# A change to a kernel

A Trainium2 kernel in raw Bass. Each change is traced through the code before it is run; then its result is given, and at the end why.

## The inputs

From the reference program:

~~~python
kernel_name = 'mk_seq_postln_d1_jaxref_r8_02c4b4'
_drawn_inputs = setup_inputs
def setup_inputs(seed: int=0):
    np.random.seed(seed)
    _w = jnp.asarray
    def _L0_attn_setup():
        import jax, jax.numpy as jnp
        import numpy as np
        DIM = 128
        HEADS = 16
        DIM_HEAD = DIM // HEADS
        LATENT = DIM // 4
        SCALE = DIM_HEAD ** (-0.5)
        key = jax.random.key(seed)
        ks = jax.random.split(key, 8)
        B, S = (2, 256)
        init = lambda k, shape, fan_in: jax.random.normal(k, shape, jnp.float32) * fan_in ** (-0.5)
        return {'x': jax.random.normal(ks[0], (B, S, DIM), jnp.float32), 'Wq': init(ks[1], (DIM, DIM), DIM), 'bq': jnp.zeros((DIM,), jnp.float32), 'Wl': init(ks[2], (DIM, LATENT), DIM), 'bl': jnp.zeros((LATENT,), jnp.float32), 'Wk': init(ks[3], (LATENT, DIM), LATENT), 'bk': jnp.zeros((DIM,), jnp.float32), 'Wv': init(ks[4], (LATENT, DIM), LATENT), 'bv': jnp.zeros((DIM,), jnp.float32), 'Wo': init(ks[5], (DIM, DIM), DIM), 'bo': jnp.zeros((DIM,), jnp.float32)}
    _L0_attn_in = _L0_attn_setup()
    def _L0_ffn_setup():
        import jax, jax.numpy as jnp
        import numpy as np
        B, L, H, E, FF, C = (4, 256, 128, 8, 512, 2)
        key = jax.random.key(seed)
        ks = jax.random.split(key, 6)
        s = 0.02
        return {'x': jax.random.normal(ks[0], (B, L, H), dtype=jnp.float32), 'Wg': jax.random.normal(ks[1], (H, E), dtype=jnp.float32) * s, 'W1': jax.random.normal(ks[2], (E, H, FF), dtype=jnp.float32) * s, 'b1': jnp.zeros((E, FF), dtype=jnp.float32), 'W2': jax.random.normal(ks[3], (E, FF, H), dtype=jnp.float32) * s, 'b2': jnp.zeros((E, H), dtype=jnp.float32)}
    _L0_ffn_in = _L0_ffn_setup()
    _d = {'L0_attn_x': _L0_attn_in['x'], 'L0_attn_Wq': _L0_attn_in['Wq'], 'L0_attn_bq': _L0_attn_in['bq'], 'L0_attn_Wl': _L0_attn_in['Wl'], 'L0_attn_bl': _L0_attn_in['bl'], 'L0_attn_Wk': _L0_attn_in['Wk'], 'L0_attn_bk': _L0_attn_in['bk'], 'L0_attn_Wv': _L0_attn_in['Wv'], 'L0_attn_bv': _L0_attn_in['bv'], 'L0_attn_Wo': _L0_attn_in['Wo'], 'L0_attn_bo': _L0_attn_in['bo'], 'L0_ffn_Wg': _L0_ffn_in['Wg'], 'L0_ffn_W1': _L0_ffn_in['W1'], 'L0_ffn_b1': _L0_ffn_in['b1'], 'L0_ffn_W2': _L0_ffn_in['W2'], 'L0_ffn_b2': _L0_ffn_in['b2']}
    _x0 = _d['L0_attn_x']
    _d['L0_attn_x'] = jax.random.normal(jax.random.fold_in(jax.random.key(seed), 1), (16, 256, 128), dtype=_x0.dtype)
    del _x0
    return _d
def setup_inputs(seed=0):
    import zlib
    import numpy as np
    out = dict(_drawn_inputs(seed))
    spreads = {'L0_attn_bq': (0.0, 0.436),
     'L0_attn_bl': (0.0, 0.1),
     'L0_attn_bk': (0.0, 0.8),
     'L0_attn_bv': (0.0, 0.1),
     'L0_attn_bo': (0.0, 0.1),
     'L0_ffn_b1': (0.0, 0.427),
     'L0_ffn_b2': (0.0, 0.1)}
    factors = {}
    for name, (base, spread) in spreads.items():
        noise = np.random.default_rng([zlib.crc32(name.encode()), seed]).standard_normal(out[name].shape)
        drawn = base * np.exp(spread * noise) if base else spread * noise
        out[name] = jnp.asarray(drawn.astype(out[name].dtype))
    for name, factor in factors.items():
        out[name] = (out[name] * factor).astype(out[name].dtype)
    return out
~~~

## The kernel

This version passes the check below. Parts that the changes do not touch are left out, as marked.

~~~python
from contextlib import ExitStack
import concourse.bass as bass
from concourse import mybir
P = 128
ALU = mybir.AluOpType
ACT = mybir.ActivationFunctionType
AX = mybir.AxisListType.X
F32 = mybir.dt.float32
F32R = mybir.dt.float32r
BF16 = mybir.dt.bfloat16
F16 = mybir.dt.float16
I32 = mybir.dt.int32
U32 = mybir.dt.uint32
BATCHES, SEQ, D = 16, 256, 128
HEADS, DH, LATENT = 16, 8, 32
EXPERTS, FF = 8, 512
TOKENS = BATCHES * SEQ
CAPACITY = TOKENS * 2 // EXPERTS
TILES = TOKENS // P
PAIRS = BATCHES // 2
NPART = TILES * EXPERTS
SCALE = DH ** -0.5
EPS = 1e-5
NR = NG = 4
TERMS = 3
GATED = D + EXPERTS
CHUNKS = CAPACITY // P
SEARCH_STEPS = 12
FBLK = FF // P
HOT_PARTS = 8
ID_BASE = TOKENS // 2
PREP_AT = {0: "xT", 1: "q", 2: "latent", 4: "k", 12: "v"}
MAX_AT = {3: "max3", 7: "max0", 9: "max1", 13: "max2"}
TAIL_AT = {5: "norm0", 6: "norm1", 8: "oT", 10: "y", 14: "xcT", 15: "logits"}
BANK = {"xT": 0, "latent": 0, "q": 1, "k": 0, "v": 1, "max3": 1, "max0": 1, "max1": 1, "max2": 0,
        "norm0": 1, "norm1": 0, "oT": 0, "y": 0, "xcT": 1, "logits": 0}
READS = {"latent": "xT", "q": "xT", "k": "latent", "v": "latent", "oT": "norm0", "y": "oT", "logits": "xcT"}
FIRST_BANK = [k % 3 for k in range(HEADS - 1)] + [1]
FIRST_AGO = [next(a for a in range(1, 5) if FIRST_BANK[(k - a) % HEADS] == FIRST_BANK[k]) for k in range(HEADS)]
def half_jobs(prep, this, nxt, tail):
    jobs = {}
    if prep:
        jobs.update(PREP_AT)
    jobs.update({s: j for s, j in MAX_AT.items() if (this if j == "max3" else nxt)})
    if tail:
        jobs.update(TAIL_AT)
    return sorted(jobs.items())
def uses(jobs):
    return [sum(BANK[j] == bank for j in jobs) for bank in range(2)]
PROLOGUE = list(PREP_AT.values()) + ["max0", "max1", "max2"]
FIRST = [half_jobs(True, True, True, False), half_jobs(False, True, True, True)]
MIDDLE = [half_jobs(True, True, True, True), half_jobs(False, True, True, True)]
LAST = [half_jobs(False, True, True, True), half_jobs(False, True, False, True)]
N_FIRST, N_MIDDLE, N_LAST = (uses([j for h in body for _, j in h]) for body in (FIRST, MIDDLE, LAST))
BASE_FIRST = uses(PROLOGUE)
BASE_MIDDLE = [b + n for b, n in zip(BASE_FIRST, N_FIRST)]
BASE_LAST = [b + (PAIRS - 2) * n for b, n in zip(BASE_MIDDLE, N_MIDDLE)]
BASE_END = [b + n for b, n in zip(BASE_LAST, N_LAST)]
def numbers(jobs, base):
    base, out = list(base), {}
    for job in jobs:
        out[job] = base[BANK[job]]
        base[BANK[job]] = base[BANK[job]] + 1
    return out
class Half:
    def __init__(self, n, side, first=False, last=False):
        self.n, self.side, self.b = n, side, 2 * n + side
# ... lines 68 to 74 left out
        before = uses([j for _, j in body[0]]) if side else [0, 0]
        self.side_0 = numbers([j for _, j in body[0]], base)
        self.uses = numbers([j for _, j in body[side]], [b + k for b, k in zip(base, before)])
        self.jobs = dict(body[side])
        self.after = (side + 1) % 2
        self.after_pair = n + side
def passed(engine, waits):
    engine.sem_inc(waits, 1)
def run_pairs(engine, body, last_pairs=1):
    for side in range(2):
        body(Half(0, side, first=True))
    with engine.Fori(1, PAIRS - last_pairs) as n:
        for side in range(2):
            body(Half(n, side))
    for n in range(PAIRS - last_pairs, PAIRS):
        for side in range(2):
            body(Half(n, side, last=(n == PAIRS - 1)))
def post_ln_layer(nc, x, Wq, bq, Wl, bl, Wk, bk, Wv, bv, Wo, bo, Wg, W1, b1, W2, b2, out):
    with ExitStack() as ctx:
        def sb(name, shape, dt=F32):
            return ctx.enter_context(nc.sbuf_tensor(name, shape, dt))
        def psum(name, shape):
            return ctx.enter_context(nc.psum_tensor(name, shape, F32))
        def sem(name):
            return ctx.enter_context(nc.semaphore(name))
        q_split = nc.dram_tensor("q_split", [PAIRS, NR, TERMS, DH, NG, 2, SEQ], F32, kind="Internal").ap()
        k_split = nc.dram_tensor("k_split", [PAIRS, NR, TERMS, DH, NG, 2, SEQ], F32, kind="Internal").ap()
        x1_table = nc.dram_tensor("x1_table", [TOKENS, GATED], F32, kind="Internal").ap()
        summed = nc.dram_tensor("summed", [TOKENS, D], F32, kind="Internal").ap()
        token_list = nc.dram_tensor("token_list", [EXPERTS, CAPACITY], U32, kind="Internal").ap()
        banks = psum("banks", [P, 8, 512])
        ps_first, ps_job = banks[:, 0:3], banks[:, 3:5]
        ps_second = banks[:, 5:7]
        ps_pv = banks[:, 7].rearrange("p (r i) -> p r i", r=2)
        ps_up, ps_turn = banks[:, 0:4], banks[:, 4]
        ps_a = ps_job[:, 0]
        ident = sb("ident", [P, P])
# ... lines 112 to 126 left out
        x_pair, xT = sb("x_pair", [P, 4, D]), sb("xT", [P, 2 * SEQ])
# ... lines 128 to 131 left out
        q_hi, q_lo = sb("q_hi", [P, 2 * SEQ], F32R), sb("q_lo", [P, 2 * SEQ], F32R)
        v_stage = sb("v_stage", [P, 4, D])
        v_ones = sb("v_ones", [P, 2, 2, HEADS, 32])
        q_stack = sb("q_stack", [P, 2, NR, NG, SEQ], F32R)
        k_first = sb("k_first", [P, 2, NG, SEQ], F32R)
        k_second = sb("k_second", [P, 2, NG, SEQ], F32R)
        row_max = sb("row_max", [P, NR, 2 * NG])
        shift_t = sb("shift_t", [2 * NG, NR, P], F32R)
        probs = sb("probs", [P, 8, 2 * SEQ])
        oT_raw = sb("oT_raw", [P, NR, SEQ])
        den = sb("den", [P, 2, HEADS])
        o_nat, oT = sb("o_nat", [P, 2, D]), sb("oT", [P, SEQ])
        resid, xc = sb("resid", [P, 2, D]), sb("xc", [P, 2, D])
        stats, mean_var = sb("stats", [P, 2, 6]), sb("mean_var", [P, 2, 2])
        xcT = sb("xcT", [P, SEQ])
        xc_all = sb("xc_all", [P, TILES, D])
        var_all, rstd = sb("var_all", [P, TILES]), sb("rstd", [P, TILES])
        logits = sb("logits", [P, TILES, EXPERTS])
        late_in = sem("late_in")
        weights_in, consts_set, perm_done = sem("weights_in"), sem("consts_set"), sem("perm_done")
# ... lines 152 to 155 left out
        rows_biased, latent_one, k_kept = sem("rows_biased"), sem("latent_one"), sem("k_kept")
        hi_done, k_cut, q_cut = sem("hi_done"), sem("k_cut"), sem("q_cut")
        split_stored = sem("split_stored")
        q_in = [sem(f"q_in{r}") for r in range(NR)]
        k_first_in = [sem(f"k_first_in{s}") for s in range(2)]
        shift_in = [sem(f"shift_in{r}") for r in range(NR)]
        first_full, first_free = sem("first_full"), sem("first_free")
        second_full, exp_done = sem("second_full"), sem("exp_done")
        v_ready, pv_done, o_copied = sem("v_ready"), sem("pv_done"), sem("o_copied")
        den_done, stats_done, mv_done = sem("den_done"), sem("stats_done"), sem("mv_done")
        pool_waits, act_waits, dve_waits = sem("pool_waits"), sem("act_waits"), sem("dve_waits")
        shift_ones, indices_set, own, own_loop = sem("shift_ones"), sem("indices_set"), sem("own"), sem("own_loop")
        var_kept, centred, xc_kept = sem("var_kept"), sem("centred"), sem("xc_kept")
        lg = sb("lg", [P, TILES, EXPERTS])
        lgT = sb("lgT", [P, 2 * P])
        abs_col, abs_row, bound = sb("abs_col", [P, 1]), sb("abs_row", [1, 1]), sb("bound", [1, 1])
        bound_col = sb("bound_col", [P, 1])
        quarters, widths = sb("quarters", [P, SEARCH_STEPS + 1, 4]), sb("widths", [P, SEARCH_STEPS + 1, 4])
        thr, next_thr = sb("thr", [P, 4]), sb("next_thr", [P, 4])
# ... lines 175 to 222 left out
        block = ctx.enter_context(nc.Block())
        def last_free(engine, job, uses_of):
            number = uses_of[job]
            if not (type(number) is int and number == 0):
                engine.wait_ge(job_free[BANK[job]], number)
        def made(engine, job, uses_of):
            engine.wait_ge(job_full[BANK[job]], uses_of[job] + 1)
        def copied_out(engine, job, uses_of):
            engine.wait_ge(job_free[BANK[job]], uses_of[job] + 1)
# ... lines 232 to 234 left out
        N_WEIGHTS, N_LATE = 8, 5
        QT = TILES // 4
        @block.sync
        def _(sp):
# ... lines 239 to 251 left out
            def store_split(pair):
                for cut, parts, dram in ((q_cut, (q_hi, q_hi, q_lo), q_split), (k_cut, (k_hi, k_lo, k_hi), k_split)):
                    sp.wait_ge(cut, pair + 1)
                    for t, part in enumerate(parts):
                        sp.dma_start(dram[pair, :, t].rearrange("r d g s i -> r (d g s i)"),
                                     part[:].bitcast(F32)).then_inc(split_stored, 16)
            def load_k(pair, side):
                for r in range(NR):
                    sp.dma_start(k_first[32 * r + DH:32 * r + 32, side].rearrange("p g i -> p (g i)").bitcast(F32),
                                 k_split[pair, r, :, :, :, side].rearrange("t d g i -> (t d) g i")
                                 ).then_inc(k_first_in[side], 16)
            def load_x(pair):
                sp.dma_start(x_pair[:], x_tiled[:, bass.ds(4 * pair, 4)]).then_inc(x_pair_in, 16)
            def load_q(pair, side, r):
                sp.dma_start(q_stack[32 * r + DH:32 * r + 32, side, r].rearrange("p g i -> p (g i)").bitcast(F32),
                             q_split[pair, r, :, :, :, side].rearrange("t d g i -> (t d) g i")).then_inc(q_in[r], 16)
            def load_shift(job, uses_of, side):
                r = int(job[3])
                copied_out(sp, job, uses_of)
                sp.dma_start(q_stack[32 * r:32 * r + 1, side, r].rearrange("p g i -> p (g i)").bitcast(F32),
                             shift_t[:, r, :].bitcast(F32)).then_inc(shift_in[r], 16)
            STORES = 16 * 2 * TERMS
# ... lines 274 to 308 left out
            def load_expert(e, side):
                sp.dma_start(w1_buf[:, side], W1[e]).then_inc(w_in[side], 16)
                sp.dma_start(w2_buf[:, side], W2[e].rearrange("(c f) h -> f c h", f=P)).then_inc(w_in[side], 16)
# ... lines 312 to 335 left out
        def _(pool):
            g = nc.gpsimd
            g.memset(ident[:], 0.0).then_inc(hi_done, 1)
            pool.wait_ge(hi_done, 1)
            g.affine_select(out=ident[:], in_=ident[:], compare_op=ALU.not_equal, fill=1.0, base=0,
                            pattern=[[-1, P]], channel_multiplier=1).then_inc(consts_set, 1)
            g.memset(ones[:], 1.0).then_inc(consts_set, 1)
            g.memset(eps_col[:], EPS).then_inc(consts_set, 1)
            g.memset(q_stack[:].bitcast(F32), 0.0).then_inc(consts_set, 1)
            g.memset(k_first[:].bitcast(F32), 0.0).then_inc(consts_set, 1)
            g.memset(v_ones[:], 0.0).then_inc(hi_done, 1)
            pool.wait_ge(hi_done, 2)
            g.memset(v_ones[:, :, :, :, DH:DH + 1], 1.0).then_inc(consts_set, 1)
            def split(uses_of):
                for job, full, hi, lo_, done in (("q", q_full, q_hi, q_lo, q_cut), ("k", k_full, k_hi, k_lo, k_cut)):
                    copied_out(pool, job, uses_of)
                    passed(pool, pool_waits)
                    g.tensor_tensor(lo_[:], full, hi[:].bitcast(F32), ALU.subtract).then_inc(done, 1)
            def copy_v(batch, side):
                passed(pool, pool_waits)
                src = v_stage[:, 2 * side:2 * side + 2].rearrange("p j (h d) -> p j h d", h=HEADS)
                g.tensor_copy(v_ones[:, side, :, :, 0:DH], src).then_inc(v_ready, 1)
            def keep_centred(batch):
                pool.wait_ge(centred, 2 * batch + 2)
                passed(pool, pool_waits)
                g.tensor_copy(xc_all[:, bass.ds(2 * batch, 2)], xc[:]).then_inc(xc_kept, 1)
            g.iota(part_i[:], pattern=[[0, 2]], base=0, channel_multiplier=1).then_inc(indices_set, 1)
            g.iota(col_i[:, 0], pattern=[[0, 16], [1, EXPERTS]], base=0, channel_multiplier=0).then_inc(indices_set, 1)
            g.iota(col_i[:, 1], pattern=[[1, 16], [0, EXPERTS]], base=0, channel_multiplier=0).then_inc(indices_set, 1)
            g.iota(iota32_i[:], pattern=[[1, 32]], base=0, channel_multiplier=0).then_inc(indices_set, 1)
            g.iota(token_i[:], pattern=[[P, TILES]], base=-ID_BASE, channel_multiplier=1).then_inc(indices_set, 1)
# ... lines 367 to 378 left out
            def half(h):
                if h.side == 0:
                    if h.prev:
                        pool.wait_ge(pv_done, 4 * h.b)
                    copy_v(h.b + 1, 1)
                    if h.prep:
                        split(h.uses)
                elif h.ahead:
                    pool.wait_ge(pv_done, 4 * h.b)
                    copied_out(pool, "v", h.side_0)
                    copy_v(h.b + 1, 0)
# ... lines 390 to 393 left out
            for q in range(HOT_PARTS):
                ts = slice(q * TILES // HOT_PARTS, (q + 1) * TILES // HOT_PARTS)
                pool.wait_ge(hot_b_made, q + 1)
                ids = token_id[:, ts].unsqueeze(2).unsqueeze(3).to_broadcast([P, TILES // HOT_PARTS, EXPERTS, 32])
                g.tensor_tensor(hot_b[:, ts], hot_b[:, ts], ids, ALU.mult).then_inc(hot_id_made, 1)
            pool.wait_ge(index_in, 16)
            pool.wait_ge(table_out, 16)
# ... lines 401 to 441 left out
        def _(act):
            s = nc.scalar
            act.wait_ge(weights_in, 16 * N_WEIGHTS)
            act.dma_start(rows[:, :, 0:D], x_tiled).then_inc(rows_in, 16)
            def evacuate(job, uses_of):
                if job not in ("xT", "latent", "k", "q", "v", "oT", "xcT"):
                    return
                made(act, job, uses_of)
                bank = ps_job[:, BANK[job]]
                if job == "xT":
                    ins = s.copy(xT[:], bank)
                elif job == "latent":
                    ins = s.activation(latT[0:LATENT], bank[0:LATENT], ACT.Identity, bias=bl_col[:, 0:1])
                elif job in ("k", "q"):
                    full, hi, col = (k_full, k_hi, bk_col) if job == "k" else (q_full, q_hi, bq_col)
                    s.activation(hi[:], bank, ACT.Identity, bias=col[:, 0:1])
                    ins = s.activation(full, bank, ACT.Identity, bias=col[:, 0:1])
                elif job == "v":
                    ins = s.copy(v_stage[:].rearrange("p a b -> p (a b)"), bank)
                elif job == "oT":
                    ins = s.copy(oT[:], bank[:, 0:SEQ])
                else:
                    ins = s.copy(xcT[:], bank[:, 0:SEQ])
                ins.then_inc(job_free[BANK[job]], 1)
            def keep_k(pair, side):
                act.wait_ge(k_first_in[side], 64 * (pair + 1))
                s.activation(k_second[:, side], k_first[:, side], ACT.Identity,
                             bias=shift_rows[:, 0:1]).then_inc(k_kept, 1)
            act.wait_ge(consts_set, 3)
            s.activation(warm[:], eps_col[:, 0:1], ACT.Exp).then_inc(warmed, 1)
            act.wait_ge(bias_out, 1)
            act.wait_ge(shift_ones, 1 + NR)
            in_prologue = numbers(PROLOGUE, [0, 0])
            for job in PROLOGUE:
                evacuate(job, in_prologue)
            keep_k(0, 0)
            def half(h):
                for k in range(HEADS):
                    r, gg = divmod(k, NG)
                    head = 16 * h.b + k
                    if k in h.jobs:
                        job = h.jobs[k]
                        if job in ("k", "q"):
                            act.wait_ge(k_cut if job == "k" else q_cut, h.n + 1)
                            act.wait_ge(split_stored, 16 * 2 * TERMS * (h.n + 1))
                        if job == "v":
                            act.wait_ge(v_ready, h.b + 2)
                        evacuate(job, h.uses)
                    act.wait_ge(second_full, head + 1)
                    if gg == 0 and (h.prev or r >= 2):
                        act.wait_ge(pv_done, 4 * h.b + r - 1)
                    s.activation(probs[:, 4 * (r % 2) + gg], ps_second[:, k % 2], ACT.Exp,
                                 scale=SCALE).then_inc(exp_done, 1)
                    if k == 5 and h.nxt:
                        keep_k(h.after_pair, h.after)
                    if k == 11:
                        act.wait_ge(pv_done, 4 * h.b + 2)
                        if h.prev:
                            made(act, "norm1", h.uses)
                        s.copy(oT_raw[:, 0:2].rearrange("p r i -> p (r i)"),
                               ps_pv.rearrange("p r i -> p (r i)")).then_inc(o_copied, 1)
            run_pairs(act, half)
            at_end = numbers(TAIL_AT.values(), BASE_END)
            evacuate("oT", at_end)
            evacuate("xcT", at_end)
            act.wait_ge(var_kept, BATCHES)
            s.activation(rstd[:], var_all[:], ACT.Sqrt, bias=eps_col[:, 0:1]).then_inc(var_rooted, 1)
            act.wait_ge(rstd_made, 1)
            act.wait_ge(xc_kept, BATCHES)
            with act.Fori(0, TILES) as t:
                s.activation(rows[:, bass.ds(t, 1), 0:D].rearrange("p o d -> p (o d)"),
                             xc_all[:, bass.ds(t, 1)].rearrange("p o d -> p (o d)"),
                             ACT.Copy, scale=rstd[:, bass.ds(t, 1)]).then_inc(rows_scaled, 1)
            act.wait_ge(lg_made, 1)
            s.activation(rows[:, :, D:GATED], lg[:], ACT.Sigmoid).then_inc(gates_made, 1)
            act.wait_ge(b1_out, 1)
            def gelu(n, blk):
                for f in range(FBLK):
                    act.wait_ge(up_full, 16 * n + 4 * blk + f + 1)
                    if f == 0 and not (type(n) is int and blk < 2):
                        act.wait_ge(down_full, 4 * n + blk - 1)
                    passed(act, act_waits)
                    s.activation(hT[:, blk % 2, f], ps_up[:, f], ACT.Gelu,
                                 bias=b1_cols[:, bass.ds(FBLK * (2 * n + blk // 2) + f, 1)]).then_inc(gelu_done, 1)
# ... lines 526 to 530 left out
            def normalise(q):
                act.wait_ge(f_biased, q + 1)
                for t in range(QT * q, QT * (q + 1)):
                    s.activation(xc_all[:, t], xc_all[:, t], ACT.Identity, scale=f_rstd[:, t:t + 1],
                                 bias=f_bias[:, t:t + 1]).then_inc(f_done, 1)
            for q in range(4):
                act.wait_ge(f_averaged, QT * (q + 1))
                s.activation(f_sd[:, q * QT:(q + 1) * QT].unsqueeze(2), f_mv[:, q * QT:(q + 1) * QT, 1:2], ACT.Sqrt,
                             bias=eps_col[:, 0:1]).then_inc(f_rooted, 1)
# ... lines 540 to 543 left out
        def _(pe):
            t_ = nc.tensor
            pe.wait_ge(weights_in, 16 * N_WEIGHTS)
            pe.wait_ge(consts_set, 2)
            pe.wait_ge(perm_done, 4)
            pe.wait_ge(latent_one, 1)
            for i in range(2):
                mm = t_.matmul(ps_pv[:, 0, i:i + 1], bias_perm[:, i], ones[0:1, 0:1], start=True, stop=True)
            mm.then_inc(bias_made, 1)
            def run_job(job, uses_of, batch, tail_batch=None):
                last_free(pe, job, uses_of)
                if job in READS:
                    copied_out(pe, READS[job], uses_of)
                if job == "oT":
                    copied_out(pe, "norm1", uses_of)
                bank = ps_job[:, BANK[job]]
                if job == "xT":
                    pe.wait_ge(x_pair_in, 16 * (batch + 1))
                    for c in range(4):
                        mm = t_.transpose(bank[:, c * P:(c + 1) * P], x_pair[:, c], ident[:])
                elif job == "latent":
                    mm = t_.matmul(bank[0:LATENT, :], wl[:], xT[:], start=True, stop=True)
                elif job == "k":
                    mm = t_.matmul(bank, wk[:], latT[0:LATENT], start=True, stop=True)
                elif job == "q":
                    mm = t_.matmul(bank, wq[:], xT[:], start=True, stop=True)
                elif job == "v":
                    for c in range(4):
                        o = bank[:, c * D:(c + 1) * D]
                        mm = t_.matmul(o, latT[:, c * P:(c + 1) * P], wv[:], start=True, stop=True)
                elif job.startswith("max"):
                    r = int(job[3])
                    pe.wait_ge(first_free, 16 * batch + 4 * (r + 1))
                    mm = t_.transpose(bank[0:2 * NG, 0:P], row_max[:, r], ident[:])
                elif job.startswith("norm"):
                    i = int(job[4])
                    pe.wait_ge(o_copied, 2 * tail_batch + 2)
                    for r in range(NR):
                        mm = t_.transpose(bank[:, r * P:(r + 1) * P], oT_raw[:, r, i * P:(i + 1) * P], ident[:])
                elif job == "oT":
                    for i in range(2):
                        mm = t_.transpose(bank[:, i * P:(i + 1) * P], o_nat[:, i], ident[:])
                elif job == "y":
                    for i in range(2):
                        o = bank[:, i * D:(i + 1) * D]
                        mm = t_.matmul(o, oT[:, i * P:(i + 1) * P], wo[:], start=True, stop=True)
                elif job == "xcT":
                    pe.wait_ge(centred, 2 * tail_batch + 2)
                    for i in range(2):
                        mm = t_.transpose(bank[:, i * P:(i + 1) * P], xc[:, i], ident[:])
                else:
                    for i in range(2):
                        mm = t_.matmul(bank[:, i * EXPERTS:(i + 1) * EXPERTS], xcT[:, i * P:(i + 1) * P], wg[:],
                                       start=True, stop=True)
                mm.then_inc(job_full[BANK[job]], 1)
            def first_pass(batch, side, pair, k, fresh):
                r, gg = divmod(k, NG)
# ... lines 601 to 605 left out
                    pe.wait_ge(first_free, 16 * batch + k - FIRST_AGO[k] + 1)
                for i in range(2):
                    o = ps_first[:, FIRST_BANK[k], i * SEQ:(i + 1) * SEQ]
                    mm = t_.matmul(o, q_stack[:, side, r, gg, i * P:(i + 1) * P], k_first[:, side, gg],
                                   start=True, stop=True)
                mm.then_inc(first_full, 1)
            def pv(batch, side, r):
                for j in range(2):
                    for gg in range(NG):
                        mm = t_.matmul(ps_pv[32 * gg:32 * gg + 32, r % 2], v_ones[:, side, j, NR * r + gg],
                                       probs[:, 4 * (r % 2) + gg, j * SEQ:(j + 1) * SEQ],
                                       start=(j == 0), stop=(j == 1), tile_position=(0, 32 * gg))
                mm.then_inc(pv_done, 1)
            in_prologue = numbers(PROLOGUE, [0, 0])
            for job in PREP_AT.values():
                run_job(job, in_prologue, 0)
            pe.wait_ge(bias_out, 1)
            for k in range(HEADS):
                if k in MAX_AT and MAX_AT[k] != "max3":
                    run_job(MAX_AT[k], in_prologue, 0)
                first_pass(0, 0, 0, k, True)
            def half(h):
                for k in range(HEADS):
# ... lines 629 to 643 left out
                    if h.prev or k >= 2:
                        pe.wait_ge(exp_done, 16 * h.b + k - 1)
                    for j in range(2):
                        mm = t_.matmul(ps_second[:, k % 2, j * SEQ:(j + 1) * SEQ],
                                       k_second[:, h.side, gg, j * P:(j + 1) * P],
                                       q_stack[:, h.side, r, gg], start=True, stop=True)
                    mm.then_inc(second_full, 1)
                    if k == 2 and h.prev:
                        pe.wait_ge(exp_done, 16 * h.b)
                        pv(h.b - 1, 1 - h.side, 3)
                    if k in (6, 10, 14):
                        group = k // 4 - 1
                        pe.wait_ge(exp_done, 16 * h.b + 4 * (group + 1))
                        if group == 0:
                            pe.wait_ge(v_ready, h.b + 1)
                            if h.prev:
                                pe.wait_ge(o_copied, 2 * h.b)
                        if group == 2:
                            pe.wait_ge(o_copied, 2 * h.b + 1)
                        pv(h.b, h.side, group)
            run_pairs(pe, half)
            pe.wait_ge(exp_done, 16 * BATCHES)
            pv(BATCHES - 1, 1, 3)
            at_end = numbers(TAIL_AT.values(), BASE_END)
            for job in TAIL_AT.values():
                run_job(job, at_end, None, BATCHES - 1)
            dv = [0]
            def dve_step(n=1):
                dv[0] += n
                pe.wait_ge(dve_a, dv[0])
            pe.wait_ge(late_in, 16 * N_LATE)
            t_.transpose(ps_second[:, 0, 0:EXPERTS * FBLK], b1_rows[:],
                         ident[0:EXPERTS * FBLK, 0:EXPERTS * FBLK]).then_inc(pe_a, 1)
            dve_step()
            for i in range(2):
                mm = t_.transpose(ps_a[:, i * P:(i + 1) * P], lg[:, 16 * i:16 * i + 16].rearrange("p t e -> p (t e)"), ident[:])
            mm.then_inc(pe_a, 1)
            dve_step()
            t_.transpose(ps_pv[0:1, 0, 0:P], abs_col[:], ident[:]).then_inc(pe_a, 1)
            dve_step()
            t_.matmul(ps_a[:, 0:1], ones[0:1, :], bound[:], start=True, stop=True).then_inc(pe_a, 1)
            for n in range(SEARCH_STEPS):
                pe.wait_ge(counted, 3 * n + 3)
                t_.matmul(ps_pv[:, 0, 0:3], same_eb[:], counts[:], start=True, stop=True).then_inc(totalled, 1)
            dve_step()
            t_.matmul(ps_a[:, 0:2 * EXPERTS], ones[:], lo_hi[:].rearrange("p a e -> p (a e)"), start=True,
                      stop=True).then_inc(pe_a, 1)
            dve_step()
            t_.matmul(ps_pv[:, 0, 0:EXPERTS], ones_b[:], gt_sum[:], start=True, stop=True).then_inc(pe_a, 1)
            def prefix(mask, which):
                flat = mask[:].rearrange("p t e -> p (t e)")
                for i in range(2):
                    mm = t_.matmul(ps_pv[:, 1, i:i + 1], flat[:, i * P:(i + 1) * P], ones_b[:, 0:1], start=True, stop=True)
                mm.then_inc(pe_a, 1)
                dve_step()
                t_.matmul(ps_a[:, 0:NPART], upper_b[:], flat, start=True, stop=False, skip_group_check=True)
# ... lines 700 to 703 left out
                t_.matmul(ps_a[:, P:2 * P], second, before_b[:], start=False, stop=True,
                          skip_group_check=True).then_inc(pe_a, 1)
            dve_step()
            prefix(tie, 0)
            dve_step()
            prefix(sel, 1)
            for t in range(TILES):
# ... lines 711 to 713 left out
                for q in range(2):
                    mm = t_.matmul(ps_second[:, q, 0:P], hot_a[:, t, 4 * q:4 * q + 4].rearrange("p e s -> p (e s)"),
                                   hot_b[:, t, 4 * q:4 * q + 4].rearrange("p e s -> p (e s)"),
                                   start=(t == 0), stop=(t == TILES - 1))
            mm.then_inc(pe_a, 1)
            def turn(n, blk):
                side, hb = divmod(blk, 2)
                pe.wait_ge(taken_in[blk], 64 * (n + 1))
                if not (type(n) is int and n == 0 and blk == 0):
                    pe.wait_ge(turned_copied, 4 * n + blk)
                for c in range(4):
                    mm = t_.transpose(ps_turn[:, c * P:(c + 1) * P], taken[:, side, 4 * hb + c, 0:D], ident[:])
                mm.then_inc(turned, 1)
            def up(n, blk, fs):
                side = blk // 2
                if fs[0] == 0:
                    if blk % 2 == 0:
                        pe.wait_ge(w_in[side], 32 * (n + 1))
                    pe.wait_ge(turned_copied, 4 * n + blk + 1)
                for f in fs:
                    if not (type(n) is int and n == 0 and blk == 0):
                        pe.wait_ge(gelu_done, 16 * n + 4 * blk + f - 3)
                    t_.matmul(ps_up[:, f], w1_buf[:, side, f * P:(f + 1) * P], takenT[:, blk % 2],
                              start=True, stop=True).then_inc(up_full, 1)
            def down(n, blk, early):
                side = blk // 2
                pe.wait_ge(gelu_done, 16 * n + 4 * blk + 4)
                if not early:
                    pe.wait_ge(y_summed, 4 * n + blk - 1)
                for c in range(4):
                    for f in range(FBLK):
                        mm = t_.matmul(ps_second[:, blk % 2, c * P:(c + 1) * P], hT[:, blk % 2, f, c * P:(c + 1) * P],
                                       w2_buf[:, side, f], start=(f == 0), stop=(f == FBLK - 1))
                mm.then_inc(down_full, 1)
            pe.wait_ge(found, 1)
            def four_blocks(n, begin):
                turn(n, 0)
                if not begin:
                    down(n - 1, 3, False)
                up(n, 0, (0, 1))
                for blk in range(1, 4):
                    turn(n, blk)
                    up(n, blk - 1, (2, 3))
                    up(n, blk, (0,))
                    down(n, blk - 1, begin and blk < 3)
                    up(n, blk, (1,))
                up(n, 3, (2, 3))
# ... lines 761 to 765 left out
        def _(dve):
# ... lines 767 to 771 left out
            for nat, perm in ((wq_nat[:], wq[:]), (wk_nat[:], wk[:]), (bias_rows[:, 0], bias_perm[:, 0]),
                              (bias_rows[:, 1], bias_perm[:, 1])):
                v.tensor_copy(perm.rearrange("p (r d g) -> p r d g", r=NR, g=NG),
                              nat.rearrange("p (r g d) -> p r d g", r=NR, g=NG)).then_inc(perm_done, 1)
            for r in range(NR):
                v.memset(shift_rows[32 * r:32 * r + 1], 1.0).then_inc(shift_ones, 1)
            dve.wait_ge(bias_made, 1)
            v.tensor_copy(bq_col[:], ps_pv[:, 0, 0:1])
            v.tensor_copy(bk_col[:], ps_pv[:, 0, 1:2]).then_inc(bias_out, 1)
            def take_maxima(batch, k):
                r, gg = divmod(k, NG)
                dve.wait_ge(first_full, 16 * batch + k + 1)
                v.tensor_reduce(row_max[:, r, 2 * gg:2 * gg + 2],
                                ps_first[:, FIRST_BANK[k]].rearrange("p (i j) -> p i j", i=2),
                                AX, ALU.max).then_inc(first_free, 1)
            def evacuate(job, uses_of, batch, tail):
                if job in ("xT", "latent", "k", "q", "v", "oT", "xcT"):
                    return
                made(dve, job, uses_of)
                bank = ps_job[:, BANK[job]]
                if job.startswith("max"):
                    r = int(job[3])
                    if not (type(batch) is int and batch == 0):
                        dve.wait_ge(shift_in[r], 16 * batch)
                    ins = v.tensor_scalar(shift_t[:, r], bank[0:2 * NG, 0:P], -1.0, None, ALU.mult)
                elif job.startswith("norm"):
                    i = int(job[4])
                    heads = bank.rearrange("p (h c) -> p h c", c=32)
                    v.reciprocal(den[:, i].unsqueeze(2), heads[:, :, DH:DH + 1]).then_inc(den_done, 1)
                    dve.wait_ge(den_done, 2 * tail + i + 1)
                    ins = v.tensor_tensor(o_nat[:, i].rearrange("p (h d) -> p h d", d=DH), heads[:, :, 0:DH],
                                          den[:, i].unsqueeze(2).to_broadcast([P, HEADS, DH]), ALU.mult)
                elif job == "y":
                    if not (type(tail) is int and tail == 0):
                        dve.wait_ge(centred, 2 * tail)
                    else:
                        dve.wait_ge(rows_biased, 1)
                    ins = v.tensor_tensor(resid[:], bank[:, 0:2 * D].rearrange("p (i d) -> p i d", i=2),
                                          rows[:, bass.ds(2 * tail, 2), 0:D], ALU.add)
                else:
                    ins = v.tensor_copy(logits[:, bass.ds(2 * tail, 2)],
                                        bank[:, 0:2 * EXPERTS].rearrange("p (i e) -> p i e", i=2))
                ins.then_inc(job_free[BANK[job]], 1)
            def finish(stage, uses_of, tail):
                if stage == 0:
                    copied_out(dve, "y", uses_of)
                    for i in range(2):
                        v.bn_stats(stats[:, i], resid[:, i]).then_inc(stats_done, 1)
                elif stage == 1:
                    dve.wait_ge(stats_done, 2 * tail + 2)
                    passed(dve, dve_waits)
                    for i in range(2):
                        v.bn_aggr(mean_var[:, i], stats[:, i]).then_inc(mv_done, 1)
                else:
                    dve.wait_ge(mv_done, 2 * tail + 2)
                    if not (type(tail) is int and tail == 0):
                        dve.wait_ge(xc_kept, tail)
                    for i in range(2):
                        v.tensor_scalar(xc[:, i], resid[:, i], mean_var[:, i, 0:1], None,
                                        ALU.subtract).then_inc(centred, 1)
                    v.tensor_copy(var_all[:, bass.ds(2 * tail, 2)].unsqueeze(2), mean_var[:, :, 1:2]).then_inc(var_kept, 1)
            sent, chained = [0], [0]
            def for_pe(ins):
                sent[0] += 1
                ins.then_inc(dve_a, 1)
                dve.wait_ge(dve_a, sent[0])
            def link(ins):
                chained[0] += 1
                ins.then_inc(own, 1)
                dve.wait_ge(own, chained[0])
            for n in range(SEARCH_STEPS + 1):
# ... lines 843 to 859 left out
            def half(h):
                for k in range(HEADS):
                    if k in h.jobs:
                        job = h.jobs[k]
                        evacuate(job, h.uses, h.b if job == "max3" else h.b + 1, h.b - 1)
                    if h.nxt:
                        take_maxima(h.b + 1, k)
                    if k in (10, 11, 12) and h.prev:
                        finish(k - 10, h.uses, h.b - 1)
                    if k == 3 and h.prev:
                        dve.wait_ge(pv_done, 4 * h.b)
                        v.tensor_copy(oT_raw[:, 2:4], ps_pv).then_inc(o_copied, 1)
            run_pairs(dve, half)
            dve.wait_ge(pv_done, 4 * BATCHES)
            v.tensor_copy(oT_raw[:, 2:4], ps_pv).then_inc(o_copied, 1)
            at_end = numbers(TAIL_AT.values(), BASE_END)
            for job in TAIL_AT.values():
                evacuate(job, at_end, None, BATCHES - 1)
                if job == "y":
                    for stage in range(3):
                        finish(stage, at_end, BATCHES - 1)
            read = [0]
            def from_pe():
                read[0] += 1
                dve.wait_ge(pe_a, read[0])
            dve.wait_ge(var_rooted, 1)
            v.reciprocal(rstd[:], rstd[:]).then_inc(rstd_made, 1)
            dve.wait_ge(rstd_made, 1)
            v.tensor_tensor(lg[:], logits[:], rstd[:].unsqueeze(2).to_broadcast([P, TILES, EXPERTS]),
                            ALU.mult).then_inc(lg_made, 1)
            dve.wait_ge(lg_made, 1)
            for_pe(v.memset(abs_row[:], 0.0))
# ... lines 892 to 956 left out
            def scales(q):
                part = slice(QT * q, QT * (q + 1))
                dve.wait_ge(f_rooted, q + 1)
                v.reciprocal(f_rstd[:, part], f_sd[:, part]).then_inc(f_inverted, 1)
                dve.wait_ge(f_inverted, q + 1)
                v.scalar_tensor_tensor(out=f_bias[:, part].unsqueeze(2), in0=f_mv[:, part, 0:1], scalar=-1.0,
                                       in1=f_rstd[:, part].unsqueeze(2), op0=ALU.mult, op1=ALU.mult).then_inc(f_biased, 1)
            def copy_turned(n, blk):
                dve.wait_ge(turned, 4 * n + blk + 1)
                v.tensor_copy(takenT[:, blk % 2], ps_turn).then_inc(turned_copied, 1)
                if blk % 2:
                    side = blk // 2
                    e = 2 * n + side
                    if not (type(n) is int and n == 0):
                        dve.wait_ge(y_made, 8 * (e - 2) + 8)
                    v.tensor_copy(gates[:, side].unsqueeze(2), taken[:, side, :, bass.ds(D + e, 1)]).then_inc(gates_kept, 1)
# ... lines 973 to 1009 left out
_INS = ['L0_attn_x', 'L0_attn_Wq', 'L0_attn_bq', 'L0_attn_Wl', 'L0_attn_bl', 'L0_attn_Wk', 'L0_attn_bk',
        'L0_attn_Wv', 'L0_attn_bv', 'L0_attn_Wo', 'L0_attn_bo', 'L0_ffn_Wg', 'L0_ffn_W1', 'L0_ffn_b1',
        'L0_ffn_W2', 'L0_ffn_b2']
def kernel(**inputs):
# ... lines 1014 to 1019 left out
    for name in _INS:
        a = _np.ascontiguousarray(inputs[name])
        arrays[f"in_{name}"] = a
        args.append(nc.dram_tensor(f"in_{name}", a.shape, _mybir.dt.from_np(a.dtype), kind="ExternalInput").ap())
    out = nc.dram_tensor("out", (BATCHES, SEQ, D), F32, kind="ExternalOutput").ap()
# ... lines 1025 to 1027 left out
~~~

## The check

Each version is built for the chip and then run in the instruction-level simulator with its race detector on. The run must end, and the outputs must be finite and agree with the reference within bounds. A version can fail by a data race, a semaphore race, a deadlock, NaN or inf, wrong values, a read of memory that it has not written, or a refusal by the build. The simulator fills memory that was never written with NaN and refuses most reads of bytes that still belong to an earlier tile.

## Change 1, to the kernel above

~~~diff
--- before.py
+++ after.py
@@ -30,11 +30,12 @@
 HOT_PARTS = 8
 ID_BASE = TOKENS // 2
 PREP_AT = {0: "xT", 1: "q", 2: "latent", 4: "k", 12: "v"}
-MAX_AT = {3: "max3", 7: "max0", 9: "max1", 13: "max2"}
-TAIL_AT = {5: "norm0", 6: "norm1", 8: "oT", 10: "y", 14: "xcT", 15: "logits"}
-BANK = {"xT": 0, "latent": 0, "q": 1, "k": 0, "v": 1, "max3": 1, "max0": 1, "max1": 1, "max2": 0,
-        "norm0": 1, "norm1": 0, "oT": 0, "y": 0, "xcT": 1, "logits": 0}
-READS = {"latent": "xT", "q": "xT", "k": "latent", "v": "latent", "oT": "norm0", "y": "oT", "logits": "xcT"}
+MAX_AT = {3: "max3", 6: "max0", 9: "max1", 13: "max2"}
+TAIL_AT = {5: "norm", 8: "oT", 10: "y", 14: "xcT", 15: "logits"}
+BANK = {"xT": 0, "q": 1, "latent": 0, "max3": 1, "k": 0, "norm": 1, "max0": 0, "oT": 1, "max1": 0, "y": 1, "v": 0,
+        "max2": 1, "xcT": 0, "logits": 1}
+READS = {"latent": "xT", "q": "xT", "k": "latent", "v": "latent", "oT": "norm", "y": "oT", "logits": "xcT"}
+OFFSET, SLOT = [0, DH + 1, 2 * (DH + 1), 0], [0, 0, 0, 1]
 FIRST_BANK = [k % 3 for k in range(HEADS - 1)] + [1]
 FIRST_AGO = [next(a for a in range(1, 5) if FIRST_BANK[(k - a) % HEADS] == FIRST_BANK[k]) for k in range(HEADS)]
 def half_jobs(prep, this, nxt, tail):
@@ -138,7 +139,7 @@
         row_max = sb("row_max", [P, NR, 2 * NG])
         shift_t = sb("shift_t", [2 * NG, NR, P], F32R)
         probs = sb("probs", [P, 8, 2 * SEQ])
-        oT_raw = sb("oT_raw", [P, NR, SEQ])
+        oT_raw = sb("oT_raw", [P, 2, SEQ])
         den = sb("den", [P, 2, HEADS])
         o_nat, oT = sb("o_nat", [P, 2, D]), sb("oT", [P, SEQ])
         resid, xc = sb("resid", [P, 2, D]), sb("xc", [P, 2, D])
@@ -162,6 +163,7 @@
         first_full, first_free = sem("first_full"), sem("first_free")
         second_full, exp_done = sem("second_full"), sem("exp_done")
         v_ready, pv_done, o_copied = sem("v_ready"), sem("pv_done"), sem("o_copied")
+        o_scaled = sem("o_scaled")
         den_done, stats_done, mv_done = sem("den_done"), sem("stats_done"), sem("mv_done")
         pool_waits, act_waits, dve_waits = sem("pool_waits"), sem("act_waits"), sem("dve_waits")
         shift_ones, indices_set, own, own_loop = sem("shift_ones"), sem("indices_set"), sem("own"), sem("own_loop")
@@ -345,7 +347,10 @@
             g.memset(k_first[:].bitcast(F32), 0.0).then_inc(consts_set, 1)
             g.memset(v_ones[:], 0.0).then_inc(hi_done, 1)
             pool.wait_ge(hi_done, 2)
-            g.memset(v_ones[:, :, :, :, DH:DH + 1], 1.0).then_inc(consts_set, 1)
+            for r in range(NR):
+                at = OFFSET[r] + DH
+                ins = g.memset(v_ones[:, :, :, NG * r:NG * r + NG, at:at + 1], 1.0)
+            ins.then_inc(consts_set, 1)
             def split(uses_of):
                 for job, full, hi, lo_, done in (("q", q_full, q_hi, q_lo, q_cut), ("k", k_full, k_hi, k_lo, k_cut)):
                     copied_out(pool, job, uses_of)
@@ -354,7 +359,9 @@
             def copy_v(batch, side):
                 passed(pool, pool_waits)
                 src = v_stage[:, 2 * side:2 * side + 2].rearrange("p j (h d) -> p j h d", h=HEADS)
-                g.tensor_copy(v_ones[:, side, :, :, 0:DH], src).then_inc(v_ready, 1)
+                for r in range(NR):
+                    heads = slice(NG * r, NG * r + NG)
+                    g.tensor_copy(v_ones[:, side, :, heads, OFFSET[r]:OFFSET[r] + DH], src[:, :, heads]).then_inc(v_ready, 1)
             def keep_centred(batch):
                 pool.wait_ge(centred, 2 * batch + 2)
                 passed(pool, pool_waits)
@@ -485,7 +492,7 @@
                             act.wait_ge(k_cut if job == "k" else q_cut, h.n + 1)
                             act.wait_ge(split_stored, 16 * 2 * TERMS * (h.n + 1))
                         if job == "v":
-                            act.wait_ge(v_ready, h.b + 2)
+                            act.wait_ge(v_ready, NR * (h.b + 2))
                         evacuate(job, h.uses)
                     act.wait_ge(second_full, head + 1)
                     if gg == 0 and (h.prev or r >= 2):
@@ -494,12 +501,11 @@
                                  scale=SCALE).then_inc(exp_done, 1)
                     if k == 5 and h.nxt:
                         keep_k(h.after_pair, h.after)
-                    if k == 11:
-                        act.wait_ge(pv_done, 4 * h.b + 2)
+                    if k == 15:
+                        act.wait_ge(pv_done, 4 * h.b + 3)
                         if h.prev:
-                            made(act, "norm1", h.uses)
-                        s.copy(oT_raw[:, 0:2].rearrange("p r i -> p (r i)"),
-                               ps_pv.rearrange("p r i -> p (r i)")).then_inc(o_copied, 1)
+                            made(act, "norm", h.uses)
+                        s.copy(oT_raw[:, 0], ps_pv[:, 0]).then_inc(o_copied, 1)
             run_pairs(act, half)
             at_end = numbers(TAIL_AT.values(), BASE_END)
             evacuate("oT", at_end)
@@ -554,8 +560,6 @@
                 last_free(pe, job, uses_of)
                 if job in READS:
                     copied_out(pe, READS[job], uses_of)
-                if job == "oT":
-                    copied_out(pe, "norm1", uses_of)
                 bank = ps_job[:, BANK[job]]
                 if job == "xT":
                     pe.wait_ge(x_pair_in, 16 * (batch + 1))
@@ -575,11 +579,12 @@
                     r = int(job[3])
                     pe.wait_ge(first_free, 16 * batch + 4 * (r + 1))
                     mm = t_.transpose(bank[0:2 * NG, 0:P], row_max[:, r], ident[:])
-                elif job.startswith("norm"):
-                    i = int(job[4])
+                elif job == "norm":
                     pe.wait_ge(o_copied, 2 * tail_batch + 2)
-                    for r in range(NR):
-                        mm = t_.transpose(bank[:, r * P:(r + 1) * P], oT_raw[:, r, i * P:(i + 1) * P], ident[:])
+                    for i in range(2):
+                        for slot_ in range(2):
+                            mm = t_.transpose(bank[:, (2 * i + slot_) * P:(2 * i + slot_ + 1) * P],
+                                              oT_raw[:, slot_, i * P:(i + 1) * P], ident[:])
                 elif job == "oT":
                     for i in range(2):
                         mm = t_.transpose(bank[:, i * P:(i + 1) * P], o_nat[:, i], ident[:])
@@ -612,9 +617,10 @@
             def pv(batch, side, r):
                 for j in range(2):
                     for gg in range(NG):
-                        mm = t_.matmul(ps_pv[32 * gg:32 * gg + 32, r % 2], v_ones[:, side, j, NR * r + gg],
+                        mm = t_.matmul(ps_pv[32 * gg:32 * gg + 32, SLOT[r]], v_ones[:, side, j, NR * r + gg],
                                        probs[:, 4 * (r % 2) + gg, j * SEQ:(j + 1) * SEQ],
-                                       start=(j == 0), stop=(j == 1), tile_position=(0, 32 * gg))
+                                       start=(j == 0 and r in (0, 3)), stop=(j == 1 and r in (2, 3)),
+                                       tile_position=(0, 32 * gg), skip_group_check=True)
                 mm.then_inc(pv_done, 1)
             in_prologue = numbers(PROLOGUE, [0, 0])
             for job in PREP_AT.values():
@@ -650,19 +656,19 @@
                     mm.then_inc(second_full, 1)
                     if k == 2 and h.prev:
                         pe.wait_ge(exp_done, 16 * h.b)
+                        pe.wait_ge(o_copied, 2 * h.b - 1)
                         pv(h.b - 1, 1 - h.side, 3)
                     if k in (6, 10, 14):
                         group = k // 4 - 1
                         pe.wait_ge(exp_done, 16 * h.b + 4 * (group + 1))
                         if group == 0:
-                            pe.wait_ge(v_ready, h.b + 1)
+                            pe.wait_ge(v_ready, NR * (h.b + 1))
                             if h.prev:
                                 pe.wait_ge(o_copied, 2 * h.b)
-                        if group == 2:
-                            pe.wait_ge(o_copied, 2 * h.b + 1)
                         pv(h.b, h.side, group)
             run_pairs(pe, half)
             pe.wait_ge(exp_done, 16 * BATCHES)
+            pe.wait_ge(o_copied, 2 * BATCHES - 1)
             pv(BATCHES - 1, 1, 3)
             at_end = numbers(TAIL_AT.values(), BASE_END)
             for job in TAIL_AT.values():
@@ -794,13 +800,21 @@
                     if not (type(batch) is int and batch == 0):
                         dve.wait_ge(shift_in[r], 16 * batch)
                     ins = v.tensor_scalar(shift_t[:, r], bank[0:2 * NG, 0:P], -1.0, None, ALU.mult)
-                elif job.startswith("norm"):
-                    i = int(job[4])
-                    heads = bank.rearrange("p (h c) -> p h c", c=32)
-                    v.reciprocal(den[:, i].unsqueeze(2), heads[:, :, DH:DH + 1]).then_inc(den_done, 1)
-                    dve.wait_ge(den_done, 2 * tail + i + 1)
-                    ins = v.tensor_tensor(o_nat[:, i].rearrange("p (h d) -> p h d", d=DH), heads[:, :, 0:DH],
-                                          den[:, i].unsqueeze(2).to_broadcast([P, HEADS, DH]), ALU.mult)
+                elif job == "norm":
+                    raw = bank.rearrange("p (i s g c) -> p i s g c", i=2, s=2, g=NG)
+                    dens = den[:].rearrange("p i (r g) -> p i g r", g=NG)
+                    end = OFFSET[2] + DH + 1
+                    v.reciprocal(dens[:, :, :, 0:3], raw[:, :, 0, :, DH:end:DH + 1]).then_inc(den_done, 1)
+                    v.reciprocal(dens[:, :, :, 3:4], raw[:, :, 1, :, DH:DH + 1]).then_inc(den_done, 1)
+                    dve.wait_ge(den_done, 2 * tail + 2)
+                    for i in range(2):
+                        v.tensor_tensor(o_nat[:, i].rearrange("p (r g d) -> p g r d", r=NR, g=NG)[:, :, 0:3],
+                                        raw[:, i, 0, :, 0:end].rearrange("p g (r c) -> p g r c", r=3)[:, :, :, 0:DH],
+                                        dens[:, i, :, 0:3].unsqueeze(3).to_broadcast([P, NG, 3, DH]),
+                                        ALU.mult).then_inc(o_scaled, 1)
+                    ins = v.tensor_tensor(o_nat[:, :, 3 * NG * DH:].rearrange("p i (g d) -> p i g d", g=NG),
+                                          raw[:, :, 1, :, 0:DH],
+                                          den[:, :, 3 * NG:].unsqueeze(3).to_broadcast([P, 2, NG, DH]), ALU.mult)
                 elif job == "y":
                     if not (type(tail) is int and tail == 0):
                         dve.wait_ge(centred, 2 * tail)
@@ -868,10 +882,10 @@
                         finish(k - 10, h.uses, h.b - 1)
                     if k == 3 and h.prev:
                         dve.wait_ge(pv_done, 4 * h.b)
-                        v.tensor_copy(oT_raw[:, 2:4], ps_pv).then_inc(o_copied, 1)
+                        v.tensor_copy(oT_raw[:, 1], ps_pv[:, 1]).then_inc(o_copied, 1)
             run_pairs(dve, half)
             dve.wait_ge(pv_done, 4 * BATCHES)
-            v.tensor_copy(oT_raw[:, 2:4], ps_pv).then_inc(o_copied, 1)
+            v.tensor_copy(oT_raw[:, 1], ps_pv[:, 1]).then_inc(o_copied, 1)
             at_end = numbers(TAIL_AT.values(), BASE_END)
             for job in TAIL_AT.values():
                 evacuate(job, at_end, None, BATCHES - 1)
~~~

### Trace

1. The hunks in order.
- Tables: `max0` moves from slot 7 to 6, `norm0`/`norm1` become one `norm` at slot 5, the `BANK` map changes, and `OFFSET=[0,9,18,0]`, `SLOT=[0,0,0,1]` are new.
- `oT_raw` shrinks to two slots; semaphore `o_scaled` is added.
- Pool: four memsets of ones and four `copy_v` copies, each copy raising `v_ready`.
- ACT: the `v` wait becomes `NR * (h.b + 2)`; the `ps_pv` copy moves from k=11 to k=15 and takes slot 0 only.
- PE: the `norm1` wait goes, `norm` does four transposes, `pv` accumulates r=0,1,2 in slot 0, and the `o_copied` waits change.
- DVE: one `norm` evacuation, and copies of `ps_pv[:, 1]` only.

2. Job banks. By slot, PE runs xT0, q1, latent0, max3 1, k0, norm1, max0 0, oT1, max1 0, y1, v0, max2 1, xcT0, logits1. Can two jobs overlap in a bank? `last_free` asks `job_free[BANK[job]] >= number`, and `numbers` counts through the same map. Each full middle half has seven jobs per bank, and each job waits for its bank predecessor's evacuation. The two evacuating engines therefore alternate through PE, and increments of `job_free` are ordered.

3. Prologue: bank 0 takes xT, latent, k, v, max0, max1 with numbers 0 to 5; bank 1 takes q and max2 with 0 and 1. PE reaches max0 at k=6 and needs `first_free >= 4`, which first passes 0 to 3 supply. The DVE prologue loop is left out. No printed order is inverted: max0, max1, max2 stay in sequence.

4. Can the middle half deadlock on a bank? max0 at 6 needs k released; ACT does so at slot 4, before its exp 4. max3 at 3 needs q, released at ACT slot 1. v at 12 needs max1, evacuated by DVE at 9. max2 at 13 needs y, evacuated at 10. xcT at 14 needs v, whose ACT wait is on Pool copies that need only `pv_done >= 4b`. logits needs max2 from DVE slot 13 and xcT from ACT slot 14. The next xT and q need xcT and logits. Every wait points to an earlier slot. The left-out part of PE's `half` is not guessed at.

5. `v_ready`. Four increments per batch: batch 0 brings 4, batch 1 brings 8. ACT at b=0 asks 4·2=8, so both halves of `v_stage` are copied before overwriting. At b=2 it asks 16, for batches 0 to 3. PE group 0 asks 4(b+1). The counts agree. The overwrite of `v_ones[:, side]` still follows `pv_done >= 4*h.b`.

6. The first three memsets of ones raise nothing. Does PE read them unordered? They precede the fourth memset on Pool, and PE waits on later Pool copies through `v_ready`. The Trainium skill's GPSIMD page warns that one core can run ahead into the next instruction, but an instruction's completion needs all eight cores, and each core takes its own share in order. A later Pool completion therefore covers the earlier memsets. The values and ones occupy disjoint columns, and the zero memset is separated by `pool.wait_ge(hi_done, 2)`.

7. Accumulation. Slots 0 and 1 of `ps_pv` share bank 7, so does a start flag destroy a partial sum? The Trainium skill's PSUM page says a first matmul clears the bits of the bank in its quadrants, not the data. For quadrant gg the order is r=0 (start at j=0), r=1, r=2 without start, then r=3 with start. r=0's start also clears slot 1's bits, but slot 1 is complete by then. r=3's start comes after r=2's last matmul and leaves slot 0's data. No other start writes bank 7 between k=6 and k=14. The suspicion closes on `start=(j == 0 and r in (0, 3))`.

8. Contents. r=0,1,2 fill columns 0–8, 9–17, 18–26; columns 27–31 are zero from the memset. Every other head's column adds 0 times a finite probability. M=32 writes all partitions, so nothing in either slot stays unwritten.

9. Bank 7 between engines. Batch 0: ACT at k=15 waits `pv_done >= 3`, copies, and raises `o_copied` to 1. In half 1, PE waits for 2·1−1=1 before `pv(0, 1 - h.side, 3)`; DVE waits `pv_done >= 4`, copies, and raises 2. PE group 0 waits 2. For b=6, ACT waits 27 and raises 13; PE waits 13 in half 7, DVE raises 14, and group 0 waits 14. At the end PE waits 31 and DVE raises 32. PE, ACT and DVE never overlap in this bank, and the two increments of `o_copied` alternate by a chain.

10. Does the later ACT copy stall anything? It needs r=2, issued at PE k=14 after exp 12. PE's k=2 in the next half needs that copy, while ACT's k=4 needs `pv_done >= 4b`. ACT can reach k=3 without it, so no cycle forms. The `probs` reuse waits remain in the exp lines, independent of the removed k=11 wait.

11. `oT_raw` reuse. ACT's overwrite waits `made(act, "norm", h.uses)`, so the preceding transposes are done. DVE's overwrite at k=3 follows its own evacuation of the previous `norm` at slot 5 in the half before. `norm` itself waits `o_copied >= 2*tail_batch+2`, both slots. Half 0 has no `norm` and skips the wait through `h.prev`.

12. DVE arithmetic. The bank view is 2·2·4·32=512. The step slice 8:27:9 gives 8, 17, 26, and shapes [128,2,4,3] match. `den` index 4r+g equals `NR * r + gg`. 27 columns split as 3·9, the first 8 matched with `o_nat` [128,4,3,8]. The last multiply is [128,2,4,8] from column 96 and `den` column 12. Two reciprocals per batch keep `den_done` at 2·tail+2 before any read. Is the rank legal? Each operand has three free dimensions, as the Pool `hot_b` multiply's written shape also has; the second input of each comes from SBUF, so only one tensor is in PSUM.

13. `o_nat` is written over three instructions, and only the last raises `job_free`. DVE is a strict FIFO, so its completion follows the other two, and PE's oT waits on it through `READS`. The next overwrite follows the `y` evacuation, which implies oT ran. `o_scaled` has no waiter and cannot block.

14. After the loop, `ps_a` is bank 3, last used by xcT, which ACT released before logits. logits sits in bank 4, read by DVE before `lg_made`; `ps_turn` comes much later. `ps_pv` is reused after the final `norm` waited 32.

15. No fault was found. The riskiest new access is r=3's start in the bank holding slot 0's sums; the `2 * h.b - 1` wait on `o_copied` and the group order close it. The residual risk lies in left-out lines of `half` and the SP queue, and in the operand rank. The forecast is a pass.

Verdict before the run: it passes the check (chance of passing: 84 in 100).

### Result

The version passed the check.

## Why change 1 passed

A near version failed with a data race:

~~~text
PsumBankConflict: PSUM bank conflict (core 0): PE WRITE(banks) and the earlier Activation READ(banks) both use PSUM bank 7, partitions 0-31, and nothing orders them: the earlier instruction is Activation instruction #376 and engine PE is only synchronized with Activation instructions through #375.
Prior Instruction I-1604 : ACT TensorCopy wait:S[job_full1]>=97 out=[dt.float32@oT_raw_set:[[512, 128], [1, 256]]] in=[dt.float32@banks_set+3584:[[4096, 128], [1, 256]]]  update:S[o_copied]++1
[cut]
~~~

From that version to this one:

~~~diff
--- before.py
+++ after.py
@@ -657,4 +657,5 @@
                     if k == 2 and h.prev:
                         pe.wait_ge(exp_done, 16 * h.b)
+                        pe.wait_ge(o_copied, 2 * h.b - 1)
                         pv(h.b - 1, 1 - h.side, 3)
                     if k in (6, 10, 14):
@@ -668,4 +669,5 @@
             run_pairs(pe, half)
             pe.wait_ge(exp_done, 16 * BATCHES)
+            pe.wait_ge(o_copied, 2 * BATCHES - 1)
             pv(BATCHES - 1, 1, 3)
             at_end = numbers(TAIL_AT.values(), BASE_END)
~~~

The easiest break is PSUM bank 7. ACT's `s.copy(oT_raw[:, 0], ps_pv[:, 0])` now runs after the k=15 exp, and `pv(..., 3)` writes slot 1 of the same bank. Waiting for that exp leaves the copy outside the wait. The near version's message says this: PE is synchronised through Activation #375 and the copy is #376.

Its wait `S[job_full1]>=97` places the copy. Bank 1 has 2 prologue uses, 9 in the first pair, 6·13 in the middle and 6 in half 14, so 95; max3 is 95 and norm 96, and `made` adds 1, giving 97. This is half 15's copy, so the PE writer is likely the final `pv(BATCHES - 1, 1, 3)`. There `exp_done >= 256` was the only wait; `pe.wait_ge(o_copied, 2 * BATCHES - 1)` supplies 31.

Inside the halves PE already waits at k=2 for `16 * h.b + k - 1`, that is 16b+1, the next half's first exp, which ACT issues after the copy. The added `2 * h.b - 1` wait is thus a second guard there. A run with the loop wait alone is not run.

The deciding rule is in the message and in the Trainium skill's PSUM page: two engines on one bank and quadrant collide even in different columns.

On a chip. No chip run of this version is shown, and a pass in the simulator leaves that open.

The trace in hindsight. The forecast was right. Step 9 decided it: it counted `o_copied` through both waits, including "At the end PE waits 31". Step 15 quotes only the `2 * h.b - 1` wait, while the run's pair needs the 31 at the end; in the halves the wait for exp 16b+1 already covers the copy. Steps 3 and 4 leaned on left-out lines of the DVE prologue and PE's `half`; the pass settles those doubts, and the operand rank in step 12, for this build and simulator only.

To carry over. When a PSUM copy moves behind the last instruction that a consumer waits for, check the peeled end as well as the loop: a later iteration's wait may cover the copy inside the loop and be missing after it.
